# TensorE scheduling of the closing output stage (last batch of the last attention stage) in the four-stage hybrid attention kernel

A Trainium2 kernel in raw Bass, reviewed for correctness before it was run.

## The reference

~~~python
import numpy as np
import jax
import jax.numpy as jnp
def _softmax(x, axis=-1):
    return jax.nn.softmax(x, axis=axis)
def _gelu(x):
    return jax.nn.gelu(x, approximate=True)
def _silu(x):
    return jax.nn.silu(x)
def _sigmoid(x):
    return jax.nn.sigmoid(x)
def _layernorm(x, axis=-1, eps=1e-05):
    m = jnp.mean(x, axis=axis, keepdims=True)
    v = jnp.var(x, axis=axis, keepdims=True)
    return (x - m) / jnp.sqrt(v + eps)
def _scatter_add(tgt, idx, src, axis=0):
    return tgt.at[idx].add(src)
def _segment_sum(src, seg, n):
    return jax.ops.segment_sum(src, seg, n)
kernel_name = 'mk_hybrid_d2_jaxref_r8_54c0f6'
def setup_inputs(seed: int=0):
    np.random.seed(seed)
    _w = jnp.asarray
    def _L0_attn_a_setup():
        import jax, jax.numpy as jnp
        import numpy as np
        B, T, C = (2, 256, 128)
        H = 16
        D = C // H
        SCALE = 1.0 / np.sqrt(D)
        key = jax.random.key(seed)
        k1, k2, k3 = jax.random.split(key, 3)
        x = jax.random.normal(k1, (B, T, C), dtype=jnp.float32)
        Wqkv = jax.random.normal(k2, (C, 3 * C), dtype=jnp.float32) * 0.02
        bqkv = jnp.zeros((3 * C,), dtype=jnp.float32)
        Wo = jax.random.normal(k3, (C, C), dtype=jnp.float32) * 0.02
        bo = jnp.zeros((C,), dtype=jnp.float32)
        return {'x': x, 'Wqkv': Wqkv, 'bqkv': bqkv, 'Wo': Wo, 'bo': bo}
    _L0_attn_a_in = _L0_attn_a_setup()
    def _L0_attn_b_setup():
        import jax, jax.numpy as jnp
        import numpy as np
        B, T, C = (2, 256, 128)
        DIM, H = (128, 16)
        HD = DIM // H
        key = jax.random.key(seed)
        ks = jax.random.split(key, 6)
        s_in = 1.0 / np.sqrt(C)
        s_proj = 1.0 / np.sqrt(DIM)
        return {'x': jax.random.normal(ks[0], (B, T, C), dtype=jnp.float32), 'Wqkv': jax.random.normal(ks[1], (C, 3 * DIM), dtype=jnp.float32) * s_in, 'bqkv': jnp.zeros((3 * DIM,), dtype=jnp.float32), 'r_sigma': jnp.float32(0.1), 'Wproj': jax.random.normal(ks[2], (DIM, C), dtype=jnp.float32) * s_proj, 'bproj': jnp.zeros((C,), dtype=jnp.float32)}
    _L0_attn_b_in = _L0_attn_b_setup()
    def _L0_ffn_setup():
        import jax, jax.numpy as jnp
        import numpy as np
        NUM_OPS, B, T, D = (8, 8, 64, 128)
        key = jax.random.key(seed)
        k1, k2, k3, k4 = jax.random.split(key, 4)
        x = jax.random.normal(k1, (B, T, D), dtype=jnp.float32)
        W = jax.random.normal(k2, (NUM_OPS, D, D), dtype=jnp.float32) * 0.02
        b = jnp.zeros((NUM_OPS, D), dtype=jnp.float32)
        logits = 0.001 * jax.random.normal(k3, (NUM_OPS,), dtype=jnp.float32)
        u = jax.random.uniform(k4, (NUM_OPS,), dtype=jnp.float32, minval=1e-06, maxval=1.0 - 1e-06)
        return {'x': x, 'W': W, 'b': b, 'logits': logits, 'u': u}
    _L0_ffn_in = _L0_ffn_setup()
    def _L1_attn_a_setup():
        import jax, jax.numpy as jnp
        import numpy as np
        NUM_HEADS = 16
        def _sinusoid_rel_pos(seq_len, dim):
            pos = jnp.arange(seq_len - 1, -1, -1, dtype=jnp.float32)
            inv_freq = 1.0 / 10000.0 ** (jnp.arange(0, dim, 2, dtype=jnp.float32) / dim)
            ang = pos[:, None] * inv_freq[None, :]
            return jnp.concatenate([jnp.sin(ang), jnp.cos(ang)], axis=-1)
        def _rel_shift(x):
            B, H, S, L = x.shape
            x = jnp.pad(x, ((0, 0), (0, 0), (0, 0), (1, 0)))
            x = x.reshape(B, H, L + 1, S)
            return x[:, :, 1:S + 1, :]
        key = jax.random.key(seed)
        ks = jax.random.split(key, 8)
        B, S, C = (2, 256, 128)
        Dk, Dv, H = (128, 128, NUM_HEADS)
        dk = Dk // H
        scale = 0.02
        return {'x': jax.random.normal(ks[0], (B, S, C), dtype=jnp.float32), 'Wq': jax.random.normal(ks[1], (C, Dk), dtype=jnp.float32) * scale, 'Wk': jax.random.normal(ks[2], (C, Dk), dtype=jnp.float32) * scale, 'Wv': jax.random.normal(ks[3], (C, Dv), dtype=jnp.float32) * scale, 'u': jax.random.normal(ks[4], (H, dk), dtype=jnp.float32) * scale, 'v': jax.random.normal(ks[5], (H, dk), dtype=jnp.float32) * scale, 'Wo': jax.random.normal(ks[6], (Dv, C), dtype=jnp.float32) * scale, 'bo': jnp.zeros((C,), dtype=jnp.float32)}
    _L1_attn_a_in = _L1_attn_a_setup()
    def _L1_attn_b_setup():
        import jax, jax.numpy as jnp
        import numpy as np
        D_MODEL = 128
        NUM_HEADS = 16
        HEAD_DIM = D_MODEL // NUM_HEADS
        def _rope(x):
            B, H, T, d = x.shape
            pos = jnp.arange(T, dtype=x.dtype)[:, None]
            freq_seq = jnp.arange(d // 2, dtype=x.dtype)
            inv_freq = 1.0 / 10000.0 ** (freq_seq / (d // 2))
            ang = pos * inv_freq[None, :]
            sin = jnp.sin(ang)[None, None]
            cos = jnp.cos(ang)[None, None]
            x1, x2 = (x[..., :d // 2], x[..., d // 2:])
            return jnp.concatenate((x1 * cos - x2 * sin, x1 * sin + x2 * cos), axis=-1)
        key = jax.random.key(seed)
        ks = jax.random.split(key, 9)
        B, T = (2, 256)
        s = 1.0 / np.sqrt(D_MODEL)
        inp = {'x': jax.random.normal(ks[0], (B, T, D_MODEL), dtype=jnp.float32), 'Wq': jax.random.normal(ks[1], (D_MODEL, D_MODEL), dtype=jnp.float32) * s, 'bq': jnp.zeros((D_MODEL,), dtype=jnp.float32), 'Wk': jax.random.normal(ks[2], (D_MODEL, D_MODEL), dtype=jnp.float32) * s, 'bk': jnp.zeros((D_MODEL,), dtype=jnp.float32), 'Wv': jax.random.normal(ks[3], (D_MODEL, D_MODEL), dtype=jnp.float32) * s, 'bv': jnp.zeros((D_MODEL,), dtype=jnp.float32), 'Wo': jax.random.normal(ks[4], (D_MODEL, D_MODEL), dtype=jnp.float32) * s, 'bo': jnp.zeros((D_MODEL,), dtype=jnp.float32)}
        return inp
    _L1_attn_b_in = _L1_attn_b_setup()
    def _L1_ffn_setup():
        import jax, jax.numpy as jnp
        import numpy as np
        R = 64
        key = jax.random.key(seed)
        k1, k2, k3 = jax.random.split(key, 3)
        B, S, D_IN, D_OUT = (8, 512, 128, 128)
        x = jax.random.normal(k1, (B, S, D_IN), dtype=jnp.float32)
        weight = jax.random.normal(k2, (D_OUT, D_IN), dtype=jnp.float32) * (1.0 / np.sqrt(D_IN))
        disha = jax.random.normal(k3, (R, D_OUT), dtype=jnp.float32) * 0.01
        return {'x': x, 'weight': weight, 'disha': disha}
    _L1_ffn_in = _L1_ffn_setup()
    _d = {'L0_attn_a_x': _L0_attn_a_in['x'], 'L0_attn_a_Wqkv': _L0_attn_a_in['Wqkv'], 'L0_attn_a_bqkv': _L0_attn_a_in['bqkv'], 'L0_attn_a_Wo': _L0_attn_a_in['Wo'], 'L0_attn_a_bo': _L0_attn_a_in['bo'], 'L0_attn_b_Wqkv': _L0_attn_b_in['Wqkv'], 'L0_attn_b_bqkv': _L0_attn_b_in['bqkv'], 'L0_attn_b_r_sigma': _L0_attn_b_in['r_sigma'], 'L0_attn_b_Wproj': _L0_attn_b_in['Wproj'], 'L0_attn_b_bproj': _L0_attn_b_in['bproj'], 'L0_ffn_W': _L0_ffn_in['W'], 'L0_ffn_b': _L0_ffn_in['b'], 'L0_ffn_logits': _L0_ffn_in['logits'], 'L0_ffn_u': _L0_ffn_in['u'], 'L1_attn_a_Wq': _L1_attn_a_in['Wq'], 'L1_attn_a_Wk': _L1_attn_a_in['Wk'], 'L1_attn_a_Wv': _L1_attn_a_in['Wv'], 'L1_attn_a_u': _L1_attn_a_in['u'], 'L1_attn_a_v': _L1_attn_a_in['v'], 'L1_attn_a_Wo': _L1_attn_a_in['Wo'], 'L1_attn_a_bo': _L1_attn_a_in['bo'], 'L1_attn_b_Wq': _L1_attn_b_in['Wq'], 'L1_attn_b_bq': _L1_attn_b_in['bq'], 'L1_attn_b_Wk': _L1_attn_b_in['Wk'], 'L1_attn_b_bk': _L1_attn_b_in['bk'], 'L1_attn_b_Wv': _L1_attn_b_in['Wv'], 'L1_attn_b_bv': _L1_attn_b_in['bv'], 'L1_attn_b_Wo': _L1_attn_b_in['Wo'], 'L1_attn_b_bo': _L1_attn_b_in['bo'], 'L1_ffn_weight': _L1_ffn_in['weight'], 'L1_ffn_disha': _L1_ffn_in['disha']}
    _x0 = _d['L0_attn_a_x']
    _d['L0_attn_a_x'] = jax.random.normal(jax.random.fold_in(jax.random.key(seed), 1), (4, 1024, 128), dtype=_x0.dtype)
    del _x0
    return _d
def reference(L0_attn_a_x, L0_attn_a_Wqkv, L0_attn_a_bqkv, L0_attn_a_Wo, L0_attn_a_bo, L0_attn_b_Wqkv, L0_attn_b_bqkv, L0_attn_b_r_sigma, L0_attn_b_Wproj, L0_attn_b_bproj, L0_ffn_W, L0_ffn_b, L0_ffn_logits, L0_ffn_u, L1_attn_a_Wq, L1_attn_a_Wk, L1_attn_a_Wv, L1_attn_a_u, L1_attn_a_v, L1_attn_a_Wo, L1_attn_a_bo, L1_attn_b_Wq, L1_attn_b_bq, L1_attn_b_Wk, L1_attn_b_bk, L1_attn_b_Wv, L1_attn_b_bv, L1_attn_b_Wo, L1_attn_b_bo, L1_ffn_weight, L1_ffn_disha):
    def _L0_attn_a_ref(x, Wqkv, bqkv, Wo, bo):
        import jax, jax.numpy as jnp
        import numpy as np
        B, T, C = (2, 256, 128)
        H = 16
        D = C // H
        SCALE = 1.0 / np.sqrt(D)
        Bsz, Tlen, Cdim = x.shape
        qkv = x @ Wqkv + bqkv
        qkv = qkv.reshape(Bsz, Tlen, 3, H, D)
        qkv = jnp.transpose(qkv, (2, 0, 3, 1, 4))
        q, k, v = (qkv[0], qkv[1], qkv[2])
        att = jnp.einsum('bhqd,bhkd->bhqk', q, k) * SCALE
        i = jnp.arange(Tlen)
        mask = i[None, :] >= i[:, None]
        att = jnp.where(mask[None, None], att, -jnp.inf)
        att = jax.nn.softmax(att, axis=-1)
        y = jnp.einsum('bhqk,bhkd->bhqd', att, v)
        y = jnp.transpose(y, (0, 2, 1, 3)).reshape(Bsz, Tlen, Cdim)
        y = y @ Wo + bo
        return y
    def _L0_attn_b_ref(x, Wqkv, bqkv, r_sigma, Wproj, bproj):
        import jax, jax.numpy as jnp
        import numpy as np
        B, T, C = (2, 256, 128)
        DIM, H = (128, 16)
        HD = DIM // H
        b, t, c = x.shape
        qkv = x @ Wqkv + bqkv
        qkv = qkv.reshape(b, t, 3, H, HD).transpose(2, 0, 3, 1, 4)
        q, k, v = (qkv[0], qkv[1], qkv[2])
        qn = jnp.sum(q * q, axis=-1)
        kn = jnp.sum(k * k, axis=-1)
        dot = jnp.einsum('bhid,bhjd->bhij', k, q)
        dist2 = kn[..., :, None] + qn[..., None, :] - 2.0 * dot
        Kmat = jnp.exp(-dist2 * r_sigma)
        out = jnp.einsum('bhij,bhjd->bhid', Kmat, v)
        out = out.transpose(0, 2, 1, 3).reshape(b, t, DIM)
        return out @ Wproj + bproj
    def _L0_ffn_ref(x, W, b, logits, u):
        import jax, jax.numpy as jnp
        import numpy as np
        NUM_OPS, B, T, D = (8, 8, 64, 128)
        gumbel = -jnp.log(-jnp.log(u))
        idx = jnp.argmax(jax.nn.log_softmax(logits) + gumbel)
        out = jnp.einsum('btd,de->bte', x, W[idx]) + b[idx]
        return out
    def _L1_attn_a_ref(x, Wq, Wk, Wv, u, v, Wo, bo):
        import jax, jax.numpy as jnp
        import numpy as np
        NUM_HEADS = 16
        def _sinusoid_rel_pos(seq_len, dim):
            pos = jnp.arange(seq_len - 1, -1, -1, dtype=jnp.float32)
            inv_freq = 1.0 / 10000.0 ** (jnp.arange(0, dim, 2, dtype=jnp.float32) / dim)
            ang = pos[:, None] * inv_freq[None, :]
            return jnp.concatenate([jnp.sin(ang), jnp.cos(ang)], axis=-1)
        def _rel_shift(x):
            B, H, S, L = x.shape
            x = jnp.pad(x, ((0, 0), (0, 0), (0, 0), (1, 0)))
            x = x.reshape(B, H, L + 1, S)
            return x[:, :, 1:S + 1, :]
        B, S, C = x.shape
        H = NUM_HEADS
        dk = Wq.shape[1] // H
        dv = Wv.shape[1] // H
        Q = (x @ Wq).reshape(B, S, H, dk).transpose(0, 2, 1, 3)
        K = (x @ Wk).reshape(B, S, H, dk).transpose(0, 2, 1, 3)
        V = (x @ Wv).reshape(B, S, H, dv).transpose(0, 2, 1, 3)
        r = _sinusoid_rel_pos(S, dk)
        term1 = jnp.einsum('bhqd,bhkd->bhqk', Q, K)
        term2 = jnp.einsum('bhqd,kd->bhqk', Q, r)
        term3 = jnp.einsum('hd,bhkd->bhk', u, K)[:, :, None, :]
        term4 = jnp.einsum('hd,kd->hk', v, r)[None, :, None, :]
        scores = (term1 + term3 + _rel_shift(term2 + term4)) / jnp.sqrt(jnp.asarray(dk, dtype=x.dtype))
        attn = jax.nn.softmax(scores, axis=-1)
        out = jnp.einsum('bhqk,bhkd->bqhd', attn, V).reshape(B, S, H * dv)
        return out @ Wo + bo
    def _L1_attn_b_ref(x, Wq, bq, Wk, bk, Wv, bv, Wo, bo):
        import jax, jax.numpy as jnp
        import numpy as np
        D_MODEL = 128
        NUM_HEADS = 16
        HEAD_DIM = D_MODEL // NUM_HEADS
        def _rope(x):
            B, H, T, d = x.shape
            pos = jnp.arange(T, dtype=x.dtype)[:, None]
            freq_seq = jnp.arange(d // 2, dtype=x.dtype)
            inv_freq = 1.0 / 10000.0 ** (freq_seq / (d // 2))
            ang = pos * inv_freq[None, :]
            sin = jnp.sin(ang)[None, None]
            cos = jnp.cos(ang)[None, None]
            x1, x2 = (x[..., :d // 2], x[..., d // 2:])
            return jnp.concatenate((x1 * cos - x2 * sin, x1 * sin + x2 * cos), axis=-1)
        B, T, _ = x.shape
        def proj(W, b):
            return (x @ W + b).reshape(B, T, NUM_HEADS, HEAD_DIM).transpose(0, 2, 1, 3)
        q = _rope(proj(Wq, bq))
        k = _rope(proj(Wk, bk))
        v = proj(Wv, bv)
        scores = jnp.einsum('bhqd,bhkd->bhqk', q, k) / jnp.sqrt(jnp.asarray(HEAD_DIM, dtype=x.dtype))
        attn = jax.nn.softmax(scores, axis=-1)
        ctx = jnp.einsum('bhqk,bhkd->bhqd', attn, v)
        ctx = ctx.transpose(0, 2, 1, 3).reshape(B, T, D_MODEL)
        return ctx @ Wo + bo
    def _L1_ffn_ref(x, weight, disha):
        import jax, jax.numpy as jnp
        import numpy as np
        R = 64
        result = jnp.einsum('bsd,od->bso', x, weight)
        r = disha.shape[0]
        pooled = x.reshape(*x.shape[:-1], x.shape[-1] // r, r).sum(axis=-2)
        return result + pooled @ disha
    x = L0_attn_a_x
    x = x + _L0_attn_a_ref(_layernorm(x, axis=-1), L0_attn_a_Wqkv, L0_attn_a_bqkv, L0_attn_a_Wo, L0_attn_a_bo)
    x = x + _L0_ffn_ref(_layernorm(x, axis=-1), L0_ffn_W, L0_ffn_b, L0_ffn_logits, L0_ffn_u)
    x = x + _L0_attn_b_ref(_layernorm(x, axis=-1), L0_attn_b_Wqkv, L0_attn_b_bqkv, L0_attn_b_r_sigma, L0_attn_b_Wproj, L0_attn_b_bproj)
    x = x + _L0_ffn_ref(_layernorm(x, axis=-1), L0_ffn_W, L0_ffn_b, L0_ffn_logits, L0_ffn_u)
    x = x + _L1_attn_a_ref(_layernorm(x, axis=-1), L1_attn_a_Wq, L1_attn_a_Wk, L1_attn_a_Wv, L1_attn_a_u, L1_attn_a_v, L1_attn_a_Wo, L1_attn_a_bo)
    x = x + _L1_ffn_ref(_layernorm(x, axis=-1), L1_ffn_weight, L1_ffn_disha)
    x = x + _L1_attn_b_ref(_layernorm(x, axis=-1), L1_attn_b_Wq, L1_attn_b_bq, L1_attn_b_Wk, L1_attn_b_bk, L1_attn_b_Wv, L1_attn_b_bv, L1_attn_b_Wo, L1_attn_b_bo)
    x = x + _L1_ffn_ref(_layernorm(x, axis=-1), L1_ffn_weight, L1_ffn_disha)
    return x
_drawn_inputs = setup_inputs
def setup_inputs(seed=0):
    import zlib
    import numpy as np
    out = dict(_drawn_inputs(seed))
    spreads = {'L0_attn_a_bqkv': (0.0, 0.1),
     'L0_attn_a_bo': (0.0, 0.1),
     'L0_attn_b_bqkv': (0.0, 0.1),
     'L0_attn_b_bproj': (0.0, 2.0),
     'L0_ffn_b': (0.0, 0.1),
     'L1_attn_a_bo': (0.0, 2.0),
     'L1_attn_b_bq': (0.0, 2.0),
     'L1_attn_b_bk': (0.0, 2.0),
     'L1_attn_b_bv': (0.0, 2.0),
     'L1_attn_b_bo': (0.0, 2.0)}
    factors = {'L0_attn_a_Wqkv': 4.168,
     'L1_attn_a_Wq': 63.937,
     'L1_attn_a_Wk': 57.551,
     'L1_attn_a_Wv': 8.0,
     'L1_attn_a_u': 200.0,
     'L1_attn_a_v': 200.0,
     'L1_attn_a_Wo': 8.0,
     'L1_attn_b_Wq': 200.0,
     'L1_attn_b_Wk': 200.0,
     'L1_ffn_disha': 8.0}
    for name, (base, spread) in spreads.items():
        noise = np.random.default_rng([zlib.crc32(name.encode()), seed]).standard_normal(out[name].shape)
        drawn = base * np.exp(spread * noise) if base else spread * noise
        out[name] = jnp.asarray(drawn.astype(out[name].dtype))
    for name, factor in factors.items():
        out[name] = (out[name] * factor).astype(out[name].dtype)
    return out
~~~

## The kernel before

This version deadlocked:

~~~text
DeadlockException: Deadlock detected!
simulate(): machine quiescent with 45 timeline(s) still parked — deadlock:
  core 0 I-3501: parked on SemWait { wait: SyncWait { sync_type: semaphore, id: 128, ant_name: Some("s_st"), wait_mode: sem_ge_imm, wait_value: Some(3264), wait_reg: None }, receive_overhead_ns: 0 }
  core 0 I-41973: parked on DeviceAcquire { device: Engine { engine: PE, component: WAIT_STAGE }, role: OTHER, parts: DeviceParts { mask: 65535, mode: 0 } }
  core 0 I-41973: parked on SemWait { wait: SyncWait { sync_type: semaphore, id: 166, ant_name: Some("s_rc"), wait_mode: sem_ge_imm, wait_value: Some(12), wait_reg: None }, receive_overhead_ns: 29 }
  core 0 I-41974: parked on DeviceAcquire { device: Engine { engine: PE, component: WAIT_STAGE }, role: OTHER, parts: DeviceParts { mask: 65535, mode: 0 } }
  core 0 I-41975: parked on DeviceAcquire { device: Engine { engine: PE, component: WAIT_STAGE }, role: OTHER, parts: DeviceParts { mask: 65535, mode: 0 } }
  core 0 I-41976: parked on DeviceAcquire { device: Engine { engine: PE, component: WAIT_STAGE }, role: OTHER, parts: DeviceParts { mask: 65535, mode: 0 } }
  core 0 I-41978: parked on DeviceAcquire { device: Engine { engine: PE, component: WAIT_STAGE }, role: OTHER, parts: DeviceParts { mask: 65535, mode: 0 } }
  core 0 I-41980: parked on DeviceAcquire { device: Engine { engine: PE, component: WAIT_STAGE }, role: OTHER, parts: DeviceParts { mask: 65535, mode: 0 } }
[cut]
~~~

Parts that the change does not touch are left out, as marked.

~~~python
from contextlib import ExitStack
from dataclasses import dataclass
import numpy as np
import concourse.bass as bass
from concourse import mybir
F32 = mybir.dt.float32
BF16 = mybir.dt.bfloat16
ALU = mybir.AluOpType
ACT = mybir.ActivationFunctionType
AX = mybir.AxisListType
B, T, C, H, D = 4, 1024, 128, 16, 8
P = 128
NT = T // P
HALF = 512
SLOTS = 4
STAGES = 4
MASKED, RBF, REL, ROPE = range(STAGES)
HEADS = B * H
LAST = STAGES * HEADS
EPS = 1e-5
SCALE = float(np.float32(1.0) / np.sqrt(np.float32(D)))
NOPS = 8
BIG = -1e30
QPARTS6, KPARTS6 = (0, 0, 1, 0, 2, 1), (0, 1, 0, 2, 0, 1)
BASE = 6 * D
ROW = P // 2
VCOLS = D + 1
HCOLS = NT * VCOLS
NBUF = 8
KQ_UNITS = {
# ... lines 31 to 35 left out
QK_UNITS = {
# ... lines 37 to 40 left out
NARROW_RBF = KQ_UNITS[ROPE]
UPPER = [[(t, t, 1, t % 4) for t in range(4 * i, 4 * i + 4)] for i in range(2)]
KQ_UNITS[REL] = KQ_UNITS[ROPE][:8] + [UPPER[0]] + KQ_UNITS[ROPE][8:] + [UPPER[1]]
QK_UNITS[REL] = QK_UNITS[ROPE][:8] + [UPPER[0]] + QK_UNITS[ROPE][8:] + [UPPER[1]]
NLOAD = [4, 6, 5, 4]
NPLACE = [1, 0, 2, 1]
COLUMNS = [2, 0, 4, 2]
TURN_SLOT = [3, 0, 6, 5]
# ... lines 49 to 88 left out
ROUNDS = rounds()
EXPS = sum(len(ROUNDS[n].kq) for n in range(LAST))
# ... lines 91 to 114 left out
PROJ = [2, 2, 2, 2]
STORES = [12, 12 + 4, 24, 12]
POOL_OPS = [8, 1 + 12, 6 + 16 + 1, 6 + 8]
SWAPS = [0, 0, D, 2 * D]
INTERVALS = LAST // H
US = [0.84, 1.14, 0.9, 0.66]
SPLIT_US = (1.1, 2.25, 1.1, 2.25)
OP_US = {MASKED: SPLIT_US * 2, RBF: (1.3,) + SPLIT_US * 2 + (0.7, 1.2, 0.7, 1.2), REL: SPLIT_US * 2 + (2.4,) + ((2.5,) * 3 + SPLIT_US) * 2,
         ROPE: (2.5,) * 6 + SPLIT_US * 2}
GROUPS = {MASKED: (3, 7), RBF: (4, 8, 12), REL: (3, 7, 15, 22), ROPE: (9, 13)}
APART = {MASKED: 3, RBF: 6, REL: 3, ROPE: 6}
TILES_APART = {MASKED: 1, RBF: 1, REL: 1, ROPE: 2}
# ... lines 127 to 134 left out
class Plan:
# ... lines 136 to 204 left out
    def gather(self, j, f, base):
        at = self.at
        at["gather", j, f] = base
        at["recip", j, f] = self.later(base, 12.0)
        at["keep", j, f] = self.later(at["recip", j, f], 3.0)
        at["spread", j, f] = self.later(at["keep", j, f], 4.0)
        self.pool(("pool", j, "bias", f), base + 1, 2.5)
# ... lines 212 to 231 left out
    def idle(self, j, tick):
# ... lines 233 to 238 left out
        if j >= INTERVALS:
            i, w = INTERVALS - 1, "f"
            names = [(j, i, n, h) for n in ("wo", "tf", "ff") for h in range(2)]
            for n in ("gather", "recip", "keep", "spread", "done"):
                at[n, j, i] = tick
        for name in names:
# ... lines 245 to 262 left out
PLAN = plan()
AT, FILL = PLAN.at, PLAN.fill
# ... lines 265 to 277 left out
def build(nc, a, k, out):
    records_k = nc.dram_tensor("records_k", [2 * H, BASE + 3, T], BF16, kind="Internal").ap()
    records_q = nc.dram_tensor("records_q", [2 * H, BASE + 3, T], BF16, kind="Internal").ap()
    records_r = nc.dram_tensor("records_r", [2 * H, BASE, T], BF16, kind="Internal").ap()
    records_h = nc.dram_tensor("records_h", [2 * H, BASE, T], BF16, kind="Internal").ap()
    heads_out = nc.dram_tensor("heads_out", [HEADS, P, 2 * P], F32, kind="Internal").ap()
    inverses = nc.dram_tensor("inverses", [2 * HALF // P // 2 * H, 2 * P], F32, kind="Internal").ap()
    ctx = ExitStack()
    with ctx:
        def sb(name, shape, dt=F32):
            return ctx.enter_context(nc.sbuf_tensor(name, shape, dt))
        def ps(name, shape):
            return ctx.enter_context(nc.psum_tensor(name, shape, F32))
        def sem(name):
            return ctx.enter_context(nc.semaphore(name))
# ... lines 293 to 426 left out
        PROJECTED = {0: [[(0, 1)], [(1, 0)]], 1: [[(0, 2)], [(2, 3)]], 2: [[(1, 4), (2, 5)], [(0, None)]],
# ... lines 428 to 442 left out
        SETS = 3
        NCM = [0]
# ... lines 445 to 670 left out
        def _(pe):
# ... lines 672 to 713 left out
                                           start=False, stop=True)
                else:
                    rows = slice(ROW, ROW + BASE + (6 if s == RBF else 3))
                    half = slice(ROW, P)
                    for i, (kt, q0, nt, at) in enumerate(unit):
                        hidden = s == MASKED and q0 <= kt < q0 + nt
                        end = i == len(unit) - 1
                        mm = pe.matmul(bank[:, at * P:(at + nt) * P], keys[rows, slot, kt * P:(kt + 1) * P],
                                       qs[rows, slot, q0 * P:(q0 + nt) * P], start=i == 0, stop=end and not hidden)
                        if hidden:
                            c = (at + kt - q0) * P
                            for h in range(2):
                                mm = pe.matmul(bank[:, c:c + P], halves[half, h], hide_kq[half, h], start=False,
                                               stop=end and h == 1)
                mm.then_inc(s_st, 1)
            def unit_qk(rd, u):
                n = rd.n + 2
                s, slot = stage(n), n % SLOTS
                keys, qs = rowset(s)
                unit = rd.qk[u]
                item = rd.maxes + u + (0 <= rd.turn < u)
                if u == 0:
                    pe.wait_ge(s_ld[slot], loads_to(n))
                    if n % HEADS == 0:
                        pe.wait_ge(s_kc[s], 16 * SLOTS * (4, 1, 2, 1)[(RBF, MASKED, REL, ROPE).index(s)])
                if item >= 3:
                    pe.wait_ge(s_sm, item - 2)
                else:
                    pe.wait_ge(s_pc, FILL["fill", -1, 0, "va", 1] + 1)
                if rd.s == RBF and ROUNDS[rd.n - 1].wide and u < 3:
                    pe.wait_ge(s_exp, rd.exps)
                bank = ring[:, item % 3]
                if s == REL:
                    rows = slice(0, ROW + BASE)
                    if upper(unit):
                        for i, (qt, kt, _, at) in enumerate(unit):
                            mm = pe.matmul(bank[:, at * P:(at + 1) * P], qst_up[rows, slot, qt * P:(qt + 1) * P],
                                           keys[rows, slot, kt * P:(kt + 1) * P], start=i == 0, stop=i == len(unit) - 1)
                    else:
                        (qt, k0, nt, _), = unit
                        lo, hi = k0 * P, (k0 + nt) * P
                        cut = min(max((qt + 1) * P, lo), hi)
                        for qq, p0, p1 in ((qs, lo, cut), (qst_up, cut, hi)):
                            if p1 > p0:
                                mm = pe.matmul(bank[:, p0 - lo:p1 - lo], qq[rows, slot, qt * P:(qt + 1) * P],
                                               keys[rows, slot, p0:p1], start=p0 == lo, stop=p1 == hi)
                else:
                    rows, half = slice(0, BASE), slice(0, ROW)
                    for i, (qt, k0, nt, at) in enumerate(unit):
                        hidden = s == MASKED and k0 <= qt < k0 + nt
                        end = i == len(unit) - 1
                        mm = pe.matmul(bank[:, at * P:(at + nt) * P], qs[rows, slot, qt * P:(qt + 1) * P],
                                       keys[rows, slot, k0 * P:(k0 + nt) * P], start=i == 0, stop=end and not hidden)
                        if hidden:
                            c = (at + qt - k0) * P
                            for h in range(2):
                                mm = pe.matmul(bank[:, c:c + P], halves[half, h], hide_qk[half, h], start=False,
                                               stop=end and h == 1)
                mm.then_inc(s_s, 1)
            def unit_both(rd, u):
                n, m = rd.n, rd.n + 2
                e, item = rd.exps + u, rd.maxes + u + (0 <= rd.turn < u)
                (keys, qs), (keys_m, qs_m) = rowset(stage(n)), rowset(stage(m))
                if u == 0:
                    pe.wait_ge(s_ldm[n % SLOTS], places_to(n))
                    pe.wait_ge(s_ld[m % SLOTS], loads_to(m))
                if e >= 3:
                    pe.wait_ge(s_exp, e - 2)
                low, high = slice(0, ROW), slice(ROW, P)
                scores, tops = bank_kq(rd, u), ring[:, item % 3]
                for i in range(max(len(rd.kq[u]), len(rd.qk[u]))):
                    if i < len(rd.kq[u]):
                        kt, q0, nt, at = rd.kq[u][i]
                        end, hidden = i == len(rd.kq[u]) - 1, q0 <= kt < q0 + nt
                        c = (at + kt - q0) * P
                        mm = pe.matmul(scores[:, at * P:(at + nt) * P], keys[ROW:ROW + BASE + 3, n % SLOTS, kt * P:(kt + 1) * P],
                                       qs[ROW:ROW + BASE + 3, n % SLOTS, q0 * P:(q0 + nt) * P], start=i == 0, stop=end and not hidden)
                        if end and not hidden:
                            mm.then_inc(s_st, 1)
                    if i == 0 and item >= 3:
                        pe.wait_ge(s_sm, item - 2)
                    if i < len(rd.qk[u]):
                        qt, k0, mt, to = rd.qk[u][i]
                        end_m, hidden_m = i == len(rd.qk[u]) - 1, k0 <= qt < k0 + mt
                        cm = (to + qt - k0) * P
                        mm = pe.matmul(tops[:, to * P:(to + mt) * P], qs_m[0:BASE, m % SLOTS, qt * P:(qt + 1) * P],
                                       keys_m[0:BASE, m % SLOTS, k0 * P:(k0 + mt) * P], start=i == 0, stop=end_m and not hidden_m)
                        if end_m and not hidden_m:
                            mm.then_inc(s_s, 1)
                    for h in range(2):
                        if i < len(rd.kq[u]) and hidden:
                            mm = pe.matmul(scores[:, c:c + P], halves[high, h], hide_kq[high, h], start=False, stop=end and h == 1)
                            if end and h == 1:
                                mm.then_inc(s_st, 1)
                        if i < len(rd.qk[u]) and hidden_m:
                            mm = pe.matmul(tops[:, cm:cm + P], halves[low, h], hide_qk[low, h], start=False, stop=end_m and h == 1)
                            if end_m and h == 1:
                                mm.then_inc(s_s, 1)
            def turn_max(rd):
                pe.wait_ge(s_mp, 4 * (soft_index(rd.n + 1) + 1))
                item = rd.turned()
                if item >= 3:
                    pe.wait_ge(s_sm, item - 2)
                pe.transpose(ring[:, item % 3].bitcast(BF16)[0:3 * NT, 0:P], mparts[:, (rd.n + 1) % 2].rearrange("p a t -> p (a t)"),
                             identb[:, :]).then_inc(s_s, 1)
            def take_values(n, u):
                rd = ROUNDS[n]
                e, h = rd.exps + u, n % H
                pe.wait_ge(s_exp, e + 1)
                if u == 0:
                    if n:
                        pe.wait_ge(s_ev, n)
                    if h == 0:
                        j = n // H
                        pe.wait_ge(s_pc, FILL["fill", j - 1, j, "va", 1] + 1)
                src, final = probs_of(n, u), u == len(rd.kq) - 1
                if rd.s == REL and upper(rd.kq[u]):
                    pe.wait_ge(s_up, 2 * (n - REL * HEADS) + (2 if final else 1))
                if final and rd.s == REL:
                    pe.wait_ge(s_zv, n - REL * HEADS + 1)
                    for t in range(NT):
                        g, c = t % 4, t // 4 * P
                        pe.matmul(ppv[32 * g:32 * g + 32, c:c + P], zvals[:, n % 2, t * VCOLS:t * VCOLS + 32], ident[:, :],
                                  start=False, stop=False, tile_position=(0, 32 * g))
                tiles = [(kt, q0 + i, at + i) for kt, q0, nt, at in rd.kq[u] for i in range(nt)]
                for kt, qt, at in tiles:
                    g, c = qt % 4, qt // 4 * P
                    v = h * HCOLS + kt * VCOLS
                    last = final and qt >= 4
                    if rd.s == MASKED:
                        last = u == 7 and qt == 3 or u == 8 and (kt, qt) in ((0, 0), (2, 1), (2, 2))
                    mm = pe.matmul(ppv[32 * g:32 * g + 32, c:c + P], values[:, (n // H) % 2, v:v + 32],
                                   src[:, at * P:(at + 1) * P], start=u == 0 and qt < 4, stop=last,
                                   tile_position=(0, 32 * g))
                mm.then_inc(s_pv, 1)
            def filled(name):
                if name[1] == INTERVALS and name[3] == "ff":
                    pe.wait_ge(s_pc, FILL[*name[:3], "tf", name[4]] + 1)
                elif name[1] == INTERVALS and name[3] == "wo":
                    pe.wait_ge(s_pc, FILL[*name[:4], 0])
                elif 0 <= name[1] < INTERVALS:
                    pe.wait_ge(s_pc, FILL[name])
                elif name[1] < 0 and name[2:] == (0, "va", 1):
                    pe.wait_ge(s_pc, FILL["fill", -1, 0, "ta", 0] + 1)
                elif name[1] < 0 and name[3] != "ta":
                    pe.wait_ge(s_pc, FILL["fill", -1, 0, "ta", name[4] % 2] + 1)
            def turn_norm(j, i, w, count, t):
                for h in range(2):
                    yield AT["fill", j, i, t, h]
                    filled(("fill", j, i, t, h))
                    bank = bank_of(("fill", j, i, t, h))
                    pe.wait_ge(ln[w]["xn"], NT * count + 4 * h + 4)
                    for n in range(4):
                        mm = pe.transpose(bank[:, n * P:(n + 1) * P], xn[:, 4 * h + n], ident[:, :])
                    mm.then_inc(s_pf, 1)
            def starts():
                for j in range(-1, INTERVALS - 1):
                    i = j + 1
                    s = i // B
                    yield from turn_norm(j, i, "a", i, "ta")
                    ws = {0: [wk[:, 0], wq[:, 0]], 1: [wq[:, 1], wk[:, 1]], 2: [wq[:, 2], wk[:, 2]], 3: [wq[:, 3], wk[:, 3]]}[s]
                    for n, w in enumerate(ws):
                        for h in range(2):
                            name = ("fill", j, i, "pr", 2 * n + h)
                            yield AT[name]
                            filled(name)
                            pe.matmul(bank_of(name)[:, :], w, xnT[:, h * HALF:(h + 1) * HALF], start=True, stop=True).then_inc(s_pf, 1)
                    for h in range(2):
                        name = ("fill", j, i, "va", h)
                        yield AT[name]
                        filled(name)
                        bank = bank_of(name)
                        for t in range(4):
                            mm = pe.matmul(bank[:, t * P:(t + 1) * P], xnT[:, (4 * h + t) * P:(4 * h + t + 1) * P], wv[:, s],
                                           start=True, stop=True)
                        mm.then_inc(s_pf, 1)
                    if s == RBF:
                        name = ("fill", j, i, "nm", 0)
                        yield AT[name]
                        filled(name)
                        for g in range(4):
                            if g % 2 == 0:
                                pe.wait_ge(s_sq, 2 * (i - RBF * B) + g // 2 + 1)
                            mm = pe.matmul(pm[32 * g:32 * g + 32, :], minus_sigma[:, :],
                                           work[:, g // 2, g % 2 * HALF:(g % 2 + 1) * HALF],
                                           start=True, stop=True, tile_position=(0, 32 * g))
                        mm.then_inc(s_pf, 1)
                    if s == REL:
                        name = ("fill", j, i, "zs", 0)
                        yield AT[name]
                        filled(name)
                        pe.wait_ge(s_pl, pool_ops_to(i) + 9)
                        for t in range(NT):
                            mm = pe.matmul(pm[:, t * H:(t + 1) * H], proj[:, 1, t * P:(t + 1) * P], heads_of[:, :],
                                           start=True, stop=True)
                        mm.then_inc(s_pf, 1)
            def finishes():
                for f in range(INTERVALS):
                    s, j = f // B, interval_of(f)
                    if j == INTERVALS:
                        pe.wait_ge(s_rc, soft_before(f) + 1)
                        for g in range(4):
                            mm = pe.matmul(ring[:, 4 + g // 2, g % 2 * 2 * P:(g % 2 + 1) * 2 * P], spread[:, g], dens[:, :],
                                           start=True, stop=True)
                        mm.then_inc(s_bd, 1)
                    for h in range(2):
                        name = ("fill", j, f, "wo", h)
                        yield AT[name]
                        filled(name)
                        if s == RBF:
                            pe.wait_ge(s_ot, 64 * (f + 1))
                        else:
                            pe.wait_ge(s_at, soft_before(min(f, INTERVALS - 2)) + 1)
                        if j == INTERVALS:
                            pe.wait_ge(s_od, 2)
                        for t in range(4):
                            q = (2 * t + h) * P
                            mm = pe.matmul(bank_of(name)[:, t * P:(t + 1) * P], oT[:, q:q + P], wo[:, s], start=True, stop=True)
                        mm.then_inc(s_pf, 1)
                    yield from turn_norm(j, f, "f", f, "tf")
                    for h in range(2):
                        name = ("fill", j, f, "ff", h)
                        yield AT[name]
                        filled(name)
                        pe.wait_ge(s_wf, 2)
                        for t in range(4):
                            mm = pe.matmul(bank_of(name)[:, t * P:(t + 1) * P], xnT[:, (4 * h + t) * P:(4 * h + t + 1) * P], wf[:, s // 2],
                                           start=True, stop=True)
                        mm.then_inc(s_pf, 1)
            pe.wait_ge(s_c0, NC0[0])
            start, finish = Steps(starts()), Steps(finishes())
            start.go(-1)
            pe.wait_ge(s_cm, NCM[0])
            pe.wait_ge(s_set, SETS)
            pe.wait_ge(s_dset, 3)
            pe.wait_ge(s_q0, 4)
            for rd in ROUNDS.values():
                if rd.n == H:
                    pe.wait_ge(s_c1, NC1[0])
                for u in range(rd.slots):
                    if 0 < rd.n < HEADS - 2:
                        unit_both(rd, u)
                    else:
                        if u < len(rd.kq):
                            unit_kq(rd, u)
                        if u < len(rd.qk):
                            unit_qk(rd, u)
                    if u == rd.turn:
                        turn_max(rd)
                    for n, v in values_at(rd.n, u):
                        take_values(n, v)
                    start.go(rd.tick + u)
                    finish.go(rd.tick + u)
            for u in range(4):
                for n, v in values_at(LAST, u):
                    take_values(n, v)
            finish.go(10 ** 6)
        @block.scalar
        def _(act):
            def take_out(n):
                act.wait_ge(s_pv, exps_to(n))
                if n >= SLOTS:
                    act.wait_ge(s_os[n % SLOTS], 16 * (n // SLOTS))
                if n == REL * HEADS:
                    act.wait_ge(s_ev, n)
                nc.scalar.activation(osb[:, n % SLOTS], ppv[:, 0:2 * P], ACT.Copy).then_inc(s_ev, 1)
            def exponential(rd, u):
                e = rd.exps + u
                act.wait_ge(s_st, e + 1)
                back = 3 if rd.wide or rd.s == RBF and ROUNDS[rd.n - 1].wide and u < NBUF else NBUF - 1
                if e > back:
                    act.wait_ge(s_pv, e - back)
                src = bank_kq(rd, u)
                if rd.wide:
                    src = src.rearrange("p a q -> p (a q)")
                nc.scalar.activation(probs_of(rd.n, u), src, ACT.Exp, scale=1.0 if rd.s == RBF else SCALE).then_inc(s_exp, 1)
            def normalise(j, i, w, b, earlier):
                for t in range(NT):
                    yield AT["xn" + w, j, i, t]
                    if t == 0:
                        act.wait_ge(ln[w]["rstd"], i + 1)
                        act.wait_ge(s_pf, FILL[earlier] + 1)
                    if centred_by_pool(j):
                        nc.scalar.activation(xn[:, t], xn[:, t], ACT.Identity, scale=rstd[:, 1, t:t + 1]).then_inc(ln[w]["xn"], 1)
                        continue
                    nc.scalar.activation(xn[:, t], x[:, b, t], ACT.Identity, scale=rstd[:, 1, t:t + 1], bias=shift[:, 1, t:t + 1])\
                        .then_inc(ln[w]["xn"], 1)
            def turned_norm(j, i, t):
                for h in range(2):
                    yield AT["take", j, i, t, h]
                    act.wait_ge(s_pf, FILL["fill", j, i, t, h] + 1)
                    nc.scalar.activation(xnT[:, h * HALF:(h + 1) * HALF], bank_of(("fill", j, i, t, h))[:, :], ACT.Copy).then_inc(s_pc, 1)
            def starts():
                for j in range(-1, INTERVALS - 1):
                    i = j + 1
                    s = i // B
                    if on_vector(j):
                        continue
                    if normalised_by_scalar(j):
                        yield from normalise(j, i, "a", i % B, xn_before_start(i))
                    yield from turned_norm(j, i, "ta")
                    for n, targets in enumerate(PROJECTED[s]):
                        for h in range(2):
                            yield AT["take", j, i, "pr", 2 * n + h]
                            if n == 0 and h == 0:
                                if i:
                                    act.wait_ge(s_rec, records_to(i - 1))
                                if i > 1:
                                    act.wait_ge(s_pl, pool_ops_to(i))
                                if i == 2:
                                    act.wait_ge(s_c1, NC1[0])
                            act.wait_ge(s_pf, FILL["fill", j, i, "pr", 2 * n + h] + 1)
                            bank = bank_of(("fill", j, i, "pr", 2 * n + h))
                            for slot, col in targets:
                                o = proj[:, slot, h * HALF:(h + 1) * HALF] if i else parts[:, n, 0, h * HALF:(h + 1) * HALF]
                                if col is None:
                                    ins = nc.scalar.activation(o, bank[:, :], ACT.Copy)
                                else:
                                    ins = nc.scalar.activation(o, bank[:, :], ACT.Identity, bias=cols[:, col:col + 1])
                            ins.then_inc(s_pc, 1)
                    if i == 0:
                        for n in range(2):
                            act.wait_ge(s_q0, 2 * n + 2)
                            nc.scalar.activation(parts[:, n, 1], work[:, n], ACT.Copy).then_inc(s_a0, 1)
                        act.wait_ge(s_q0, 6)
                        for e in range(6):
                            act.dma_start(records_q[0:H, e * D:(e + 1) * D], parts[:, 1, QPARTS6[e]]).then_inc(s_rec, 16)
                    if s == RBF:
                        yield AT["take", j, i, "nm", 0]
                        act.wait_ge(s_pf, FILL["fill", j, i, "nm", 0] + 1)
                        nc.scalar.activation(norms[:, 0], pm[:, :], ACT.Copy).then_inc(s_pc, 1)
                    if s == REL:
                        for h in range(2):
                            yield AT["take", j, i, "va", h]
                            act.wait_ge(s_pf, FILL["fill", j, i, "va", h] + 1)
                            nc.scalar.activation(view(H * i)[:, 4 * h:4 * h + 4, :, 0:D],
                                                 pm[:, :].rearrange("p (t h d) -> p t h d", t=4, h=H), ACT.Copy).then_inc(s_pc, 1)
            def finishes():
                for f in range(INTERVALS):
                    j = interval_of(f)
                    if on_vector(j):
                        continue
                    if j == INTERVALS:
                        yield AT["gather", j, f]
                        for slot in range(SLOTS):
                            act.wait_ge(s_os[slot], 16 * (f + 1) * H // SLOTS)
                        act.wait_ge(s_pf, FILL["fill", interval_of(f - 1), f - 1, "wo", 1] + 1)
                        for g in range(4):
                            act.dma_start(oT[:, g * 2 * P:(g + 1) * 2 * P],
                                          heads_out[f % B * H:(f % B + 1) * H, 32 * g:32 * g + D]).then_inc(s_ot, 16)
                    if normalised_by_scalar(j):
                        yield from normalise(j, f, "f", f % B, xn_before_finish(f))
                    yield from turned_norm(j, f, "tf")
            act.wait_ge(s_half, 1)
            nc.scalar.activation(warm[:, :], half_pow[:, 0:1], ACT.Copy)
            act.wait_ge(s_c0, NC0[0])
            start, finish = Steps(starts()), Steps(finishes())
            start.go(-1)
            act.wait_ge(s_ck, NCK[0])
            nc.scalar.activation(pick[:, 4], pick[:, 1], ACT.Ln).then_inc(s_ac, 1)
            act.wait_ge(s_ac, 1)
            nc.scalar.activation(pick[:, 5], pick[:, 4], ACT.Ln, scale=-1.0).then_inc(s_ac, 1)
            act.wait_ge(s_pick, 2)
            nc.scalar.activation(pick[:, 6], pick[:, 3], ACT.Exp).then_inc(s_ac, 1)
            act.wait_ge(s_pick, 3)
            nc.scalar.activation(pick[:, 8, 0:1], pick[:, 7, 0:1], ACT.Ln).then_inc(s_ac, 1)
            for rd in ROUNDS.values():
                for u in range(rd.slots):
                    if u < len(rd.kq):
                        exponential(rd, u)
                    if u == (3 if stage(rd.n - 1) == REL else 2) and rd.n > 0 and stage(rd.n - 1) != RBF:
                        take_out(rd.n - 1)
                    if u == rd.slots // 2 and soft(rd.n + 1) and stage(rd.n + 1) == REL:
                        m = rd.n + 1 - REL * HEADS
                        act.wait_ge(s_zd, m + 1)
                        if m >= 2:
                            act.wait_ge(s_zv, m - 1)
                        nc.scalar.activation(zexp[:, m % 2], zdiff[:, m % 2], ACT.Exp, scale=SCALE).then_inc(s_ze, 1)
                    start.go(rd.tick + u)
                    finish.go(rd.tick + u)
            take_out(LAST - 1)
            finish.go(10 ** 6)
        @block.vector
        def _(dve):
            def maxima(rd, u):
                n = rd.n + 2
                slot, unit = n % SLOTS, rd.qk[u]
                item = rd.maxes + u + (0 <= rd.turn < u)
                bank = ring[:, item % 3]
                dve.wait_ge(s_s, item + 1)
                if stage(n) == REL and upper(unit):
                    dve.wait_ge(s_sm, item - 2)
                    for qt, _, _, at in unit:
                        to = 2 * NT + qt
                        ins = dve.tensor_tensor_reduce(seen[:, item % 3, at * P:(at + 1) * P], bank[:, at * P:(at + 1) * P], up_seen[:, :],
                                                       1.0, 3.0 * BIG, ALU.add, ALU.max, mx[:, slot, to:to + 1])
                    ins.then_inc(s_sm, 1)
                elif len(unit) == 2 and unit[0][2] == unit[1][2]:
                    to, end = unit[0][0], NT + unit[1][0]
                    dve.tensor_reduce(mx[:, slot, to:end + 1:end - to], bank[:, :].rearrange("p (t q) -> p t q", t=2), AX.X, ALU.max)\
                        .then_inc(s_sm, 1)
# ... lines 1115 to 1247 left out
            def finishes():
                for f in range(INTERVALS):
                    s, b, j = f // B, f % B, interval_of(f)
                    xb = x[:, b]
                    if s != RBF:
                        yield AT["recip", j, f]
                        dve.wait_ge(s_dn, 64 * (soft_before(f) + 1))
                        dve.reciprocal(dens[:, :], dens[:, :]).then_inc(s_rc, 1)
# ... lines 1256 to 1343 left out
        def _(pool):
# ... lines 1345 to 1383 left out
            LN = [0]
# ... lines 1385 to 1435 left out
            def starts():
                for j in range(-1, INTERVALS - 1):
# ... lines 1438 to 1474 left out
                    K, Q, X, Y = (proj[:, e] for e in range(4))
# ... lines 1476 to 1575 left out
def shape_constants():
# ... lines 1577 to 1583 left out
    def every_head(rows):
        return np.tile(rows, (H, 1)).astype(f)
# ... lines 1586 to 1613 left out
INPUTS = ["L0_attn_a_x", "L0_attn_a_Wqkv", "L0_attn_a_bqkv", "L0_attn_a_Wo", "L0_attn_a_bo", "L0_attn_b_Wqkv",
# ... lines 1615 to 1618 left out
def kernel(**inputs):
# ... lines 1620 to 1629 left out
    for n, v in {**a, **k}.items():
        arrays[f"in_{n}"] = v
        aps[n] = nc.dram_tensor(f"in_{n}", v.shape, mybir.dt.from_np(v.dtype), kind="ExternalInput").ap()
    out = nc.dram_tensor("out_x", (B, T, C), F32, kind="ExternalOutput").ap()
# ... lines 1634 to 1637 left out
~~~

## The change

The last finish has no later round to hide behind, so it skips the DRAM round trip of the softmax reciprocals. TensorE instead broadcasts `dens` over the head rows with four `spread` matmuls into ring banks 4 and 5, and the gathered numerators are scaled from there. The change gives this block its own scheduling point, `AT["recip", j, f]`, so that it is issued at the tick where VectorE issues the matching reciprocal. Every other finish keeps its place in the TensorE stream.

~~~diff
--- before.py
+++ after.py
@@ -910,8 +910,9 @@
             def finishes():
                 for f in range(INTERVALS):
                     s, j = f // B, interval_of(f)
                     if j == INTERVALS:
+                        yield AT["recip", j, f]
                         pe.wait_ge(s_rc, soft_before(f) + 1)
                         for g in range(4):
                             mm = pe.matmul(ring[:, 4 + g // 2, g % 2 * 2 * P:(g % 2 + 1) * 2 * P], spread[:, g], dens[:, :],
                                            start=True, stop=True)
~~~

## The check

The check is the build for the chip, then a run in the instruction-level simulator with its race detector on. The run must end, and the outputs must be finite and agree with the reference within bounds. The ways it can end:

A. it passes
B. a data race: two accesses to the same memory (SBUF, PSUM or DRAM) that nothing orders, a PSUM bank conflict among them
C. a semaphore race: a wait that different increments can meet, or an increment or clear that is not ordered with a wait and can change what the wait sees
D. deadlock or hang: instructions wait on each other for ever, whether the build finds the cycle, the simulator stops, or the run times out
E. NaN or inf turns up in an output or on the way
F. wrong values: finite, but they differ from the reference by more than the check allows
G. a read of memory that was never written or still holds another tile's data, or an access out of bounds
H. the build refuses the kernel: no space, an operand or instruction that the hardware rules do not allow, or a check of the builder such as low-precision accumulation
I. the chip stops the program with an error

## The review, before the run

**The earlier stop.** `finishes()` is a generator that `finish.go(rd.tick + u)` advances, so code after one yielded step runs on until the next yield. Once batch 14's `"ff", 1` step had issued, the generator entered f = 15. There it met `pe.wait_ge(s_rc, soft_before(f) + 1)` with no yield in front. `soft_before(15)` is 4 masked + 4 REL + 3 ROPE = 11, so the wait is for 12, as in the dump. Reciprocal 12 needs the denominators of the last heads, whose score matmuls sit behind that wait in TensorE's queue. ScalarE parked on `s_st` >= 3264 fits this: with eight units in a wide RBF round, 3264 is the last unit of round 254.

**Does the new yield land late enough?** `idle` sets `at[n, j, i] = tick` for `gather`, `recip` and `done` when `j >= INTERVALS`, with i = 15. The key exists, and VectorE yields the same one. `gather` has the same tick. ScalarE's gather block waits for `s_os[slot]` >= 16·16·16/4 = 1024, which is every head stored, so that tick must already lie past the last round. TensorE therefore reaches the block in `finish.go(10 ** 6)`, after the four closing `take_values` slots.

**Chain at the tail.**
- TensorE finishes the values (`s_pv`) before it waits.
- ScalarE runs `take_out(LAST - 1)` before its own `finish.go(10 ** 6)`.
- The head stores and the `dens` loads (`s_dn` >= 64·12) follow, then the reciprocal raises `s_rc` to 12.
- TensorE broadcasts and raises `s_bd`; the scaling gives `s_od`, and `wo` waits for 2.

No visible link points backwards. The `s_at` wait uses `min(f, INTERVALS - 2)`, so it asks for 11, which batch 14 supplies.

**Ring banks 4 and 5.** Their last earlier readers are the exponentials. Every final `take_values` waits for `s_exp` >= e + 1, so TensorE has seen the last exponential before it overwrites these banks. If `wo` lands in the same banks, it follows `s_od`, after the scaling has read them. Two start=True matmuls share each bank in disjoint columns. The Trainium skill's page "PSUM — Partial Sum Buffer" says that such a start clears bits and leaves data alone; neither group accumulates later.

**`dens`.** VectorE inverts it in place and increments `s_rc` on that instruction; TensorE's read follows the wait.

**`oT`.** The tail gather waits for `s_pf` past batch 14's `"wo", 1`, the last reader. The four loads add 64 to `s_ot`, in line with 64 per finish. Earlier increments were consumed before that `wo`, so they should not meet the same wait.

**Layout.** Query tile 4c + g occupies `oT` columns g·256 + c·128. `q = (2 * t + h) * P` picks t = g and h = c. The broadcast puts group g at ring columns g·256 across the two banks, so numerators and reciprocals line up if `spread` and `dens` are both group-major. FP32 products with a selector are numerically harmless.

**Other finishes.** The yield is inside `if j == INTERVALS`, so their steps and matmul order do not change. No instruction, operand or increment is added, and the previous version already got as far as the simulator, so a build refusal is unlikely.

**Fill waits.** In the closing interval, `wo` waits for all fills before the closing finish and `ff` waits for its `tf` copy. `tf` has no branch in `filled` and relies on the `xn` wait plus bank choice. Its `xn` depends on the residual update that consumed `wo`, so a bank reused from `wo` should be ordered.

**Least trust.** The closing path itself: the old version stopped before any of it ran. The VectorE scaling, the `spread` constant, `bank_of` for interval 16 and the stores are not shown. An unordered access or a layout slip there would surface only now.

Chances: A 0.69, B 0.08, C 0.03, D 0.08, E 0.01, F 0.07, G 0.02, H 0.01, I 0.01.

Forecast: A

## The result

The version failed with a semaphore race.

~~~text
SemaphoreRace: DVE (I-62356) increments semaphore 142:s_pc from 230 to 231 and is not ordered after PE (I-42158)'s wait for it >= 230, which can be met by Activation (I-53164) (incremented it to 230) and also by this update: on hardware the wait may pass after either.
~~~

## The repair

A later version passed the same check. Against the failing version:

~~~diff
--- before.py
+++ after.py
@@ -842,19 +842,19 @@
                     last = final and qt >= 4
                     if rd.s == MASKED:
                         last = u == 7 and qt == 3 or u == 8 and (kt, qt) in ((0, 0), (2, 1), (2, 2))
                     mm = pe.matmul(ppv[32 * g:32 * g + 32, c:c + P], values[:, (n // H) % 2, v:v + 32],
                                    src[:, at * P:(at + 1) * P], start=u == 0 and qt < 4, stop=last,
                                    tile_position=(0, 32 * g))
                 mm.then_inc(s_pv, 1)
             def filled(name):
                 if name[1] == INTERVALS and name[3] == "ff":
-                    pe.wait_ge(s_pc, FILL[*name[:3], "tf", name[4]] + 1)
+                    pe.wait_ge(s_pc, FILL[*name[:3], "tf", 1] + 1)
                 elif name[1] == INTERVALS and name[3] == "wo":
                     pe.wait_ge(s_pc, FILL[*name[:4], 0])
                 elif 0 <= name[1] < INTERVALS:
                     pe.wait_ge(s_pc, FILL[name])
                 elif name[1] < 0 and name[2:] == (0, "va", 1):
                     pe.wait_ge(s_pc, FILL["fill", -1, 0, "ta", 0] + 1)
                 elif name[1] < 0 and name[3] != "ta":
                     pe.wait_ge(s_pc, FILL["fill", -1, 0, "ta", name[4] % 2] + 1)
             def turn_norm(j, i, w, count, t):
~~~

## Why

**The lines.** The fault is the wait that `filled` gives the closing `ff` steps:

`pe.wait_ge(s_pc, FILL[*name[:3], "tf", name[4]] + 1)`

The change did not write this line. The earlier version stopped at the wait for `s_rc` >= 12, ahead of the closing steps, and the new yield lets the run reach them.

**The numbers.** `s_pc` counts fills that have been taken out of PSUM.
- Each of the 16 starts has two `ta`, four `pr` and two `va` fills, which makes 128.
- The four RBF starts add an `nm` each and the four REL starts a `zs` each, which brings it to 136.
- Each of the 16 finishes has two `wo`, two `tf` and two `ff`, which makes 96.

The total is 232, and the closing finish owns the last six. With `FILL` counted from 0, their takes raise `s_pc` as follows:
- `wo` 0 and `wo` 1 raise it to 227 and 228.
- `tf` 0 and `tf` 1 raise it to 229 and 230.
- `ff` 0 and `ff` 1 raise it to 231 and 232.

So the closing `ff` 0 waits for 229 and `ff` 1 waits for 230. The wait in the message is the one before `ff` 1. Activation's increment to 230 is the `tf` 1 copy in `turned_norm`. The DVE increment from 230 to 231 is the take of `ff` 0.

**Why either can meet it.** In TensorE's order come the `tf` 0 and `tf` 1 transposes, the wait for 229, the `ff` 0 matmuls, the wait for 230 and the `ff` 1 matmuls. The wait for 229 asks only for the `tf` 0 copy. `ff` 0 can therefore finish, and VectorE can take it, while ScalarE's `tf` 1 copy is still open.

The order `tf` 0 (229), then `ff` 0 (230), is then possible. TensorE would pass the wait for 230 although the second half of `xnT` has not been copied. In the run ScalarE came first, and the checker reported that nothing forces this.

The other finishes do not have this gap. They use `pe.wait_ge(s_pc, FILL[name])`, which asks for every earlier take.

**The repair.** Its one changed line makes both `ff` steps wait for `tf` 1, that is for 230. Before `ff` 0 is issued, at most 226 + 4 = 230 increments can exist, so reaching 230 means that both `tf` copies have landed. VectorE's take needs the `ff` 0 matmuls, which now come after that wait. The second wait for 230, before `ff` 1, repeats what TensorE already knows, so it no longer matters what else has raised the count.

This cures the ordering and does not merely quiet the checker. It costs `ff` 0 its early start ahead of the `tf` 1 copy. The later version differs from the failing one by this line alone and passed, so no other line was needed.

**What is not settled.** VectorE's take of `ff` is in lines left out. Its identity rests on the count and on the engine and values in the message. No run shows the harmful order actually happening or wrong output from it.

## On a chip

By the code it could do harm: if VectorE took `ff` 0 before ScalarE's `tf` 1 copy landed, TensorE could multiply old contents of `xnT[:, HALF:]`, and half of the last batch's feed-forward output could be wrong; the wait itself would report nothing. The failing run had the benign order, so how often a chip would take the other one is not shown.

## The review in hindsight

The step that went wrong is under "Fill waits": "`ff` waits for its `tf` copy." A wait on `s_pc` names a count, not a copy, and the review took the count for the event. The forecast gave C 0.03.

The printed code held enough to see it. Counting fills gives 232, so the closing `ff` 1 waits for 230. Before it `ff` 0 waits for only 229, so the `ff` 0 take can be among the increments that make 230.

ScalarE's `finishes()` takes only `tf`, and the Trainium skill's page "PSUM — Partial Sum Buffer" rules GpSimd out of PSUM. That leaves VectorE as the taker of `ff`, a different engine from the `tf` copies. The contrast with `FILL[name]`, which asks for all earlier takes, stood a few lines below.

The review was right that the yield cures the deadlock, and it rightly put least trust in the closing path that had never run. It applied the "different increments" question to `s_ot` but not to `s_pc`.

## What to carry to other kernels

When several engines increment one counting semaphore, a wait for value v proves a given event only if the other increments that can have happened by then cannot reach v without it. For each wait, list every increment that may have happened by then and check that v cannot be reached without the wanted one. Look hardest at special cases that wait for less than "all earlier", and at code that a removed deadlock lets run for the first time.
